# A change to a kernel

A Trainium2 kernel in raw Bass. Each change is traced through the code before it is run; then its result is given, and at the end why.

## The inputs

From the reference program:

~~~python
kernel_name = 'mk_recurrent_d2_jaxref_r4_da5a5f'
~~~

The reference program's inputs, by name, type and shape:

~~~text
L0_attn_x: float32 [8, 512, 256]
L0_attn_Wq: float32 [256, 1024]
L0_attn_Wk: float32 [256, 1024]
L0_attn_Wv: float32 [256, 1024]
L0_attn_Wo: float32 [1024, 256]
L0_attn_bo: float32 [256]
L0_ffn_w_gate: int32 [768, 256]
L0_ffn_w_up: int32 [768, 256]
L0_ffn_w_down: int32 [256, 768]
L1_attn_wq: float32 [256, 256]
L1_attn_bq: float32 [256]
L1_attn_wk: float32 [256, 256]
L1_attn_bk_: float32 [256]
L1_attn_wv: float32 [256, 256]
L1_attn_bv: float32 [256]
L1_attn_wo: float32 [256, 256]
L1_attn_bo: float32 [256]
L1_ffn_w1: float32 [8, 256, 704]
L1_ffn_w3: float32 [8, 256, 704]
L1_ffn_w2: float32 [8, 704, 256]
~~~

## The kernel

This version passes the check below. Parts that the changes do not touch are left out, as marked.

~~~python
from contextlib import ExitStack
import numpy as np
import concourse.bass as bass
from concourse import mybir
from concourse.alu_op_type import AluOpType as ALU
ACT = mybir.ActivationFunctionType
AXX = mybir.AxisListType.X
F32 = mybir.dt.float32
F32R = mybir.dt.float32r
BF16 = mybir.dt.bfloat16
I32 = mybir.dt.int32
P = 128
B, T, C = 8, 512, 256
NT = T // P
NC = C // P
# ... lines 16 to 22 left out
H1, D1 = 16, 16
NG1 = 4
# ... lines 25 to 29 left out
S3 = 3 * D1
# ... lines 31 to 44 left out
    def sb(self, name, shape, dt=F32):
        return self.ctx.enter_context(self.nc.sbuf_tensor(name, shape, dt))
    def ps(self, name, shape, dt=F32):
        return self.ctx.enter_context(self.nc.psum_tensor(name, shape, dt))
    def sem(self, name):
        return self.ctx.enter_context(self.nc.semaphore(name))
def setup_constants(nc, m, c):
    c.ident = m.sb("ident", [P, P])
# ... lines 53 to 69 left out
    c.wq_hi = m.sb("wq_hi", [P, NC, NP0 * PC0], F32R)
    c.wq_lo = m.sb("wq_lo", [P, NC, NP0 * PC0], F32R)
# ... lines 72 to 78 left out
    c.rope = m.sb("rope", [P, NT, 3, D0 // 2])
    c.bo = m.sb("bo", [P, C])
# ... lines 81 to 168 left out
def layer0(nc, m, c, io):
    with ExitStack() as ctx:
        t = Mem(nc, ctx)
        x = t.sb("x", [P, 2 * NT, C])
        xn = t.sb("xn", [P, NT, C])
# ... lines 174 to 182 left out
        qs = t.sb("qs", [P, 2, T], F32R)
# ... lines 184 to 211 left out
        proj_done = t.sem("proj_done")
# ... lines 213 to 232 left out
        so_done = t.sem("so_done")
        mul_done = t.sem("mul_done")
        stats1_done = t.sem("stats1_done")
        SLOT = (3, 0, 3, 0)
        FOUR = (3, 0, 1, 2)
        HALF = (slice(0, D0), slice(D0, 2 * D0))
# ... lines 239 to 242 left out
        with nc.Block() as block:
# ... lines 244 to 305 left out
                def project(hp, i, bank):
                    cols = bass.ds(hp * PC0, PC0)
                    for k in range(NC):
                        xh, xl = (a[:, k, i * P:(i + 1) * P] for a in (xt_hi, xt_lo))
                        pe.matmul(w[:, bank, 0:PC0], xh, c.wq_hi[:, k, cols], start=(k == 0), stop=False)
                        pe.matmul(w[:, bank, 0:PC0], xh, c.wq_lo[:, k, cols], start=False, stop=False)
                        mm = pe.matmul(w[:, bank, 0:PC0], xl, c.wq_hi[:, k, cols], start=False, stop=(k == NC - 1))
                    mm.then_inc(proj_done, 1)
# ... lines 314 to 415 left out
                def out_project(i, pairs):
                    for k in pairs:
                        oh, ol = (a[:, k, i * P:(i + 1) * P] for a in (ho_hi, ho_lo))
                        pe.matmul(w[:, FOUR[i], 0:C], oh, c.wo_hi[:, k, :], start=(k == 0), stop=False)
                        pe.matmul(w[:, FOUR[i], 0:C], oh, c.wo_lo[:, k, :], start=False, stop=False)
                        mm = pe.matmul(w[:, FOUR[i], 0:C], ol, c.wo_hi[:, k, :], start=False, stop=(k == NP0 - 1))
                    if NP0 - 1 in pairs:
                        mm.then_inc(wo_done, 1)
# ... lines 424 to 483 left out
                def take_v(n, hp, i, bank):
                    act.wait_ge(proj_done, NT * n + i + 1)
                    act.copy(v_ring[:, hp % 4 * NT + i, :], w[:, bank, 4 * D0:PC0]).then_inc(v_done, 1)
# ... lines 487 to 675 left out
            def _(pool):
# ... lines 677 to 719 left out
                pool.sem_inc(qk_turned, 1)
                pool.sem_inc(av_done, 1)
                pool.sem_inc(o_lo_done, 1)
                for i in range(NT):
# ... lines 724 to 729 stand in the diff
        r1, r3 = (t.sb(f"raw{n}", [P, NC, width]) for n, width in ((1, FP1), (3, FM1)))
        r2 = t.sb("raw2", [P, NF1, C])
        w1h, w1l = ((first, t.sb(n, [P, NC, FP1], F32R)) for first, n in ((c.w1h0, "w1h1"), (c.w1l0, "w1l1")))
        w3h, w3l = (tuple(t.sb(f"{n}{u}", [P, NC, FM1], F32R) for u in range(2)) for n in ("w3h", "w3l"))
        w2h, w2l = ((first, t.sb(n, [P, NF1, C], F32R)) for first, n in ((c.w2h0, "w2h1"), (c.w2l0, "w2l1")))
        hh, hl = (t.sb(n, [P, NF1, T], F32R) for n in ("hh", "hl"))
        sg_hid = t.sb("sg_hid", [P, 2, 2, T])
        sg, hid = sg_hid[:, 0], sg_hid[:, 1]
        SPLIT = 3
# ... lines 739 to 745 stand in the diff
        shift = t.sb("shift1", [P, B * NT])
# ... lines 747 to 777 left out
        a_bias_in = t.sem("a_bias_in")
# ... lines 779 to 787 stand in the diff
            return slice(FR1, P) if f == NF1 - 1 else slice(0, P)
        with nc.Block() as block:
            @block.sync
            def _(sp):
# ... lines 792 to 811 left out
                def store(e):
                    for i in range(NT):
                        sp.wait_ge(g_done, NT * e + i + 1)
                        dst = io.gate1.rearrange("b (e k) c -> e b k c", e=E1)[bass.ds(e, 1), 2 * i:2 * i + 2]
                        sp.dma_start(dst.rearrange("o b k c -> (o b) k c"), go[:, i, :]).then_inc(g_stored, 16)
                for b in range(B):
                    sp.dma_start(xa[b], io.x1[b].rearrange("(t p) c -> p t c", p=P)).then_inc(x_in[b], 16)
                    if b == B // 2 - 1:
# ... lines 820 to 826 stand in the diff
                sp.wait_ge(xt_lo_done, NC * B)
                sp.dma_start(io.xt1_lo, c.xt1_lo[:].bitcast(F32)).then_inc(xt_stored, 16)
# ... lines 829 to 833 left out
                sp.dma_start(r1[:], io.wqkv1.rearrange("(c p) n -> p c n", p=P)).then_inc(a_w_in, 16)
                sp.wait_ge(hi2, E1)
                sp.wait_ge(lo2, E1)
# ... lines 837 to 842 stand in the diff
                pool.memset(c.sel[2 * S3:P], 0.0).then_inc(sel_set, 1)
                pool.wait_ge(sel_set, 1)
                for row in (0, 2):
                    for e in range(2):
# ... lines 847 to 858 stand in the diff
                        pool.tensor_tensor(hl[:, f, :], hid[:, f % 2, :], hh[:, f, :].bitcast(F32),
                                           ALU.subtract).then_inc(hid_lo_done, 1)
            @block.scalar
            def _(act):
# ... lines 863 to 910 left out
                for b in range(B):
# ... lines 912 to 920 left out
                    if b == SPLIT:
                        act.wait_ge(w13_in, 48)
                        act.copy(w1h[0][:], r1[:]).then_inc(hi13, 1)
                        act.copy(w3h[0][:], r3[:]).then_inc(hi13, 1)
                turned_hi(B - 1)
                act.wait_ge(w2_in, 48)
# ... lines 927 to 932 stand in the diff
                    if part < 2:
                        dve.wait_ge(hi13, 2 * e + part + 1)
                        hi, lo, raw = ((w1h, w1l, r1), (w3h, w3l, r3))[part]
                        dve.tensor_tensor(lo[u][:], raw[:], hi[u][:].bitcast(F32), ALU.subtract).then_inc(lo13, 1)
                    else:
                        dve.wait_ge(hi2, e + 1)
                        dve.tensor_tensor(w2l[u][:], r2[:], w2h[u][:].bitcast(F32), ALU.subtract).then_inc(lo2, 1)
                def split_attention(part):
                    dve.wait_ge(a_hi_done, part + 1)
# ... lines 942 to 949 stand in the diff
                        dve.tensor_tensor(c.w2l0[:, 0:NC, :], r2[:, 0:NC, :], c.w2h0[:, 0:NC, :].bitcast(F32), ALU.subtract).then_inc(a_lo_done, 1)
# ... lines 951 to 996 left out
                turned_lo(B - 1)
# ... lines 998 to 1009 stand in the diff
                    return xt[:, k, :].rearrange("p (b e k) -> p b e k", b=B, e=E1)[:, :, bass.ds(e, 1), :].rearrange("p b o k -> p b (o k)")
                def ffn(e, u):
                    pe.wait_ge(hi13, 2 * e + 2)
                    pe.wait_ge(lo13, 2 * e + 2)
                    for f in range(NF1):
                        cols = slice(f * P, (f + 1) * P)
# ... lines 1016 to 1047 left out
                for b in range(B):
# ... lines 1049 to 1052 left out
                    for k in range(NC):
                        for i in range(NT):
                            mm = pe.transpose(dn[:, b % 2 * NC + k, i * P:(i + 1) * P], xn[:, b % 2, i, k * P:(k + 1) * P], c.ident[:])
# ... lines 1056 to 1090 stand in the diff
        pt = t.sb("pt1", [P, 2, HG, NT, T])
        nm = t.sb("nm", [P, 2, NT, HG])
        sn = t.sb("sn", [P, NT, 4, 2 * D1], F32R)
        ou = t.sb("ou", [P, T])
        inv = t.sb("inv", [P, NT, HG, 1])
        on = t.sb("on", [P, NT, C])
        ot_hi, ot_lo = (t.sb(n, [P, NC, T], F32R) for n in ("ot_hi", "ot_lo"))
# ... lines 1098 to 1101 left out
        pn = t.ps("pn", [P, 512])
        w = t.ps("w1a", [P, 2, 512])
        sn_hi_done = t.sem("a_sn_hi_done")
        xs_in = t.sem("a_xs_in")
        xg_in = t.sem("a_xg_in")
        x_stored = t.sem("a_x_stored")
        x_done = t.sem("a_x_done")
# ... lines 1109 to 1125 stand in the diff
        av_done = t.sem("a_av_done")
# ... lines 1127 to 1131 left out
        ot_hi_done = t.sem("a_ot_hi_done")
        ot_lo_done = t.sem("a_ot_lo_done")
# ... lines 1134 to 1142 stand in the diff
                def load_xs(b):
                    sp.dma_start(xs_hi[:].bitcast(F32), io.xt1_hi[:, :, bass.ds(b * T, T)]).then_inc(xs_in, 16)
                    sp.dma_start(xs_lo[:].bitcast(F32), io.xt1_lo[:, :, bass.ds(b * T, T)]).then_inc(xs_in, 16)
                def load_xg(b):
                    for dst, src in ((x1, io.x1), (g1, io.gate1)):
                        sp.dma_start(dst[:], src[bass.ds(b, 1)].rearrange("o (t p) c -> p (o t) c", p=P)).then_inc(xg_in, 16)
                def store(b):
# ... lines 1150 to 1185 stand in the diff
                        if i == 0:
                            pool.wait_ge(xg_in, 32 * b + 32)
# ... lines 1188 to 1238 stand in the diff
                              start=True, stop=True).then_inc(st_done, 1)
# ... lines 1240 to 1249 left out
                def turn_n(q):
                    pe.wait_ge(sn_done, q + 1)
                    if not isinstance(q, int) or q > 3:
                        pe.wait_ge(on_done, q - 2)
                    for i in range(NT):
                        mm = pe.transpose(pn[:, i * P:(i + 1) * P], sn[:, i].rearrange("p a b -> p (a b)").bitcast(F32), c.ident[:])
# ... lines 1256 to 1274 stand in the diff
                        oh, ol = (a[:, k, i * P:(i + 1) * P] for a in (ot_hi, ot_lo))
                        pe.matmul(w[:, i % 2, 0:C], oh, wo_hi[:, k, :], start=(k == 0), stop=False)
                        pe.matmul(w[:, i % 2, 0:C], oh, wo_lo[:, k, :], start=False, stop=False)
                        mm = pe.matmul(w[:, i % 2, 0:C], ol, wo_hi[:, k, :], start=False, stop=(k == NC - 1))
                    mm.then_inc(out_done, 1)
                def group(b, g, first=False, last=False):
# ... lines 1281 to 1287 stand in the diff
                                score(q + 1, (g + 1) % NG1, h + 1, i)
# ... lines 1289 to 1333 stand in the diff
                    for g in range(NG1):
                        group(b, g, first=b == 0, last=b == B - 1)
                q = NG1 * B - 1
# ... lines 1337 to 1346 left out
            def _(dve):
# ... lines 1348 to 1352 left out
                def split_n(q, g):
# ... lines 1354 to 1357 left out
                    dve.wait_ge(sn_hi_done, q + 1)
# ... lines 1359 to 1366 stand in the diff
                    dve.reciprocal(inv[:], v[:, :, :, D1:D1 + 1]).then_inc(inv_done, 1)
# ... lines 1368 to 1382 stand in the diff
                    dve.tensor_tensor(so[:, i % 2, :], w[:, i % 2, 0:C], bo[:], ALU.add).then_inc(so_done, 1)
                def group(b, g, first=False, last=False):
# ... lines 1385 to 1391 stand in the diff
                        for i in range(NT):
                            if h < HG - 1 and more1:
# ... lines 1394 to 1421 stand in the diff
                take_n(0, 0)
                for b in range(B):
                    for g in range(NG1):
# ... lines 1425 to 1431 stand in the diff
            def _(act):
# ... lines 1433 to 1494 stand in the diff
                for q in (NG1 * B - 2, NG1 * B - 1):
# ... lines 1496 to 1498 left out
def program(nc, io):
    with ExitStack() as ctx:
# ... lines 1501 to 1503 left out
        with ExitStack() as inner:
            m0 = Mem(nc, inner)
            load_layer0(nc, m0, c, io)
# ... lines 1507 to 1518 stand in the diff
            experts(nc, c, io)
        attention1(nc, c, io)
def kernel(**inputs):
# ... lines 1522 to 1527 left out
    arrays = {
# ... lines 1529 to 1531 left out
        "bo0": a["L0_attn_bo"],
        "wg0": a["L0_ffn_w_gate"].T,
        "wu0": a["L0_ffn_w_up"].T,
# ... lines 1535 to 1541 stand in the diff
        "w3": a["L1_ffn_w3"],
        "w2": a["L1_ffn_w2"],
    }
    nc = bacc.Bacc("TRN2", target_bir_lowering=False, num_devices=1)
# ... lines 1546 to 1557 stand in the diff
    return r.results[0]["out_dram"]
~~~

## The check

Each version is built for the chip and then run in the instruction-level simulator with its race detector on. The run must end, and the outputs must be finite and agree with the reference within bounds. A version can fail by a data race, a semaphore race, a deadlock, NaN or inf, wrong values, a read of memory that it has not written, or a refusal by the build. The simulator fills memory that was never written with NaN and refuses most reads of bytes that still belong to an earlier tile.

## Change 1, to the kernel above

~~~diff
--- before.py
+++ after.py
@@ -724,6 +724,29 @@
                     rotate(0, i)
                 for b in range(B):
                     row(b, last=b == B - 1)
+def project_z(pe, c, n, s, out, xs):
+    cols = slice(s * C + n % 2 * P, s * C + n % 2 * P + P)
+    for k in range(NC):
+        pe.matmul(out, c.w1h0[:, k, cols], xs[0][:, k, :], start=(k == 0), stop=False)
+        pe.matmul(out, c.w1h0[:, k, cols], xs[1][:, k, :], start=False, stop=False)
+        mm = pe.matmul(out, c.w1l0[:, k, cols], xs[0][:, k, :], start=False, stop=(k == NC - 1))
+    mm.then_inc(c.z_done, 1)
+def round_z(act, c, n, s, src):
+    act.wait_ge(c.z_done, 2 * n + s + 1)
+    if n > 0:
+        act.wait_ge(c.z_stored, 96 * n)
+    act.activation(c.zt[:, 0, s, :], src, ACT.Identity, bias=c.bz[:, 2 * s + n % 2:2 * s + n % 2 + 1], scale=1.0).then_inc(c.zt_hi_done, 1)
+def rest_z(dve, c, n, s, src):
+    dve.wait_ge(c.zt_hi_done, 2 * n + s + 1)
+    dve.scalar_tensor_tensor(out=c.zt[:, 1, s, :], in0=src, scalar=c.bz[:, 2 * s + n % 2:2 * s + n % 2 + 1],
+                             in1=c.zt[:, 0, s, :].bitcast(F32), op0=ALU.add, op1=ALU.subtract).then_inc(c.zt_lo_done, 1)
+def store_z(sp, c, io, n):
+    for s, parts in enumerate(((0, 1, 0), (0, 0, 1))):
+        sp.wait_ge(c.zt_hi_done, 2 * n + s + 1)
+        sp.wait_ge(c.zt_lo_done, 2 * n + s + 1)
+        for r, part in enumerate(parts):
+            dst = io.z1[n % 2, s].rearrange("h (r d) t -> h r d t", d=D1)[:, r]
+            sp.dma_start(dst, c.zt[:, part, s, :].bitcast(F32)).then_inc(c.z_stored, 16)
 def experts(nc, c, io):
     with ExitStack() as ctx:
         t = Mem(nc, ctx)
@@ -739,7 +762,7 @@
         rows = [h[:].bitcast(F32).rearrange("p f t -> p (f t)")[:, r * NT * C:(r + 1) * NT * C] for h in (hh, hl) for r in range(3)]
         rows += [sg_hid[:, r].rearrange("p s t -> p (s t)") for r in range(2)]
         xa = [r.rearrange("p (t c) -> p t c", c=C) for r in rows]
-        xn = c.qn[:].rearrange("p t n -> p (t n)")[:, 0:2 * NT * C].rearrange("p (r t n) -> p r t n", r=2, t=NT)
+        xn = c.zt[:].bitcast(F32).rearrange("p l w n -> p (l w n)").rearrange("p (r t n) -> p r t n", r=2, t=NT)
         aggr = t.sb("aggr1", [P, B * NT, 2])
         dev = t.sb("dev1", [P, B * NT])
         rstd = t.sb("rstd1", [P, B * NT])
@@ -779,9 +802,6 @@
         a_bias_done = t.sem("a_bias_done")
         a_hi_done = t.sem("a_hi_done")
         a_lo_done = t.sem("a_lo_done")
-        a_proj_done = t.sem("a0_proj_done")
-        a_qn_done = t.sem("a0_qn_done")
-        own_set = t.sem("own_set")
         sel_set = t.sem("sel_set")
         GU1 = 2 * NF1 - 1
         def rows_of(f):
@@ -820,7 +840,8 @@
                         load13(0)
                 load2(0)
                 load(1)
-                sp.dma_start(c.bqkv1[:], io.bqkv1.partition_broadcast(P)).then_inc(a_bias_in, 16)
+                sp.dma_start(c.bz[:], io.bz1).then_inc(a_bias_in, 16)
+                sp.dma_start(c.bv1[:], io.bv1.partition_broadcast(P)).then_inc(a_bias_in, 16)
                 sp.dma_start(c.bo1[:], io.bo1.partition_broadcast(P)).then_inc(a_bias_in, 16)
                 sp.wait_ge(xt_hi_done, NC * B)
                 sp.dma_start(io.xt1_hi, c.xt1_hi[:].bitcast(F32)).then_inc(xt_stored, 16)
@@ -837,6 +858,7 @@
                 sp.dma_start(r2[:, 0:NC, :], io.wo1.rearrange("(c p) n -> p c n", p=P)).then_inc(a_w_in, 16)
                 store(E1 - 2)
                 store(E1 - 1)
+                store_z(sp, c, io, 0)
                 sp.wait_ge(xt_stored, 32)
             @block.gpsimd
             def _(pool):
@@ -847,12 +869,6 @@
                         pool.affine_select(out=c.sel[2 * S3:P, e, :], in_=c.sel[2 * S3:P, e, :], compare_op=ALU.not_equal, fill=1.0,
                                            base=-(row + e), pattern=[[0, T]], channel_multiplier=1).then_inc(sel_set, 1)
                     pool.wait_ge(sel_set, 3 + row)
-                pool.memset(c.own[:], 1.0).then_inc(own_set, 1)
-                pool.wait_ge(own_set, 1)
-                for e, (base, sign) in enumerate(((S3 - 1, -1), (-S3, 1))):
-                    pool.affine_select(out=c.own[:, e:e + 1], in_=c.own[:, e:e + 1], compare_op=ALU.is_ge, fill=0.0,
-                                       base=base, pattern=[[0, 1]], channel_multiplier=sign).then_inc(own_set, 1)
-                pool.wait_ge(own_set, 3)
                 for e in range(E1):
                     for f in range(NF1 - 1):
                         pool.wait_ge(hid_hi_done, NF1 * e + f + 1)
@@ -927,6 +943,9 @@
                 act.copy(w2h[0][:], r2[:]).then_inc(hi2, 1)
                 for e in range(E1):
                     ffn(e, e % 2, last=e == E1 - 1)
+                act.wait_ge(a_bias_done, 1)
+                for s in range(2):
+                    round_z(act, c, 0, s, w[:, s, :])
             @block.vector
             def _(dve):
                 def split(e, u, part):
@@ -942,8 +961,8 @@
                     if part == 0:
                         dve.scalar_tensor_tensor(out=c.w1l0[:, :, 0:C], in0=r1[:, :, 0:C], scalar=0.25,
                                                  in1=c.w1h0[:, :, 0:C].bitcast(F32), op0=ALU.mult, op1=ALU.subtract).then_inc(a_lo_done, 1)
-                        dve.wait_ge(a_bias_in, 32)
-                        dve.tensor_scalar(c.bqkv1[:, 0:C], c.bqkv1[:, 0:C], 0.25, None, ALU.mult).then_inc(a_bias_done, 1)
+                        dve.wait_ge(a_bias_in, 48)
+                        dve.tensor_scalar(c.bz[:, 0:2], c.bz[:, 0:2], 0.25, None, ALU.mult).then_inc(a_bias_done, 1)
                     elif part == 1:
                         dve.tensor_tensor(c.w1l0[:, :, C:], r1[:, :, C:], c.w1h0[:, :, C:].bitcast(F32), ALU.subtract).then_inc(a_lo_done, 1)
                     else:
@@ -998,12 +1017,8 @@
                 split(0, 0, 2)
                 for e in range(E1):
                     ffn(e, e % 2, last=e == E1 - 1)
-                dve.wait_ge(a_bias_done, 1)
-                for i in range(NT):
-                    for j, (at, width) in enumerate(((0, 2 * C), (2 * C, C))):
-                        dve.wait_ge(a_proj_done, 2 * i + j + 1)
-                        dve.tensor_tensor(c.qn[:, i, at:at + width], w[:, (2 * i + j) % 4, 0:width], c.bqkv1[:, at:at + width],
-                                          ALU.add).then_inc(a_qn_done, 1)
+                for s in range(2):
+                    rest_z(dve, c, 0, s, w[:, s, :])
             @block.tensor
             def _(pe):
                 def tokens(xt, k, e):
@@ -1056,35 +1071,22 @@
                         mm.then_inc(xn_turned, 1)
                 pe.wait_ge(xt_hi_done, NC * B)
                 pe.wait_ge(xt_lo_done, NC * B)
-                def project0(i):
-                    for j, (at, width) in enumerate(((0, 2 * C), (2 * C, C))):
-                        if i > 1:
-                            pe.wait_ge(a_qn_done, 2 * i + j - 3)
-                        out = w[:, (2 * i + j) % 4, 0:width]
-                        for k in range(NC):
-                            xh, xl = (a[:, k, i * P:(i + 1) * P] for a in (c.xt1_hi, c.xt1_lo))
-                            cols = slice(at, at + width)
-                            pe.matmul(out, xh, c.w1h0[:, k, cols], start=(k == 0), stop=False)
-                            pe.matmul(out, xh, c.w1l0[:, k, cols], start=False, stop=False)
-                            mm = pe.matmul(out, xl, c.w1h0[:, k, cols], start=False, stop=(k == NC - 1))
-                        mm.then_inc(a_proj_done, 1)
                 for e in range(E1):
                     ffn(e, e % 2)
                 pe.wait_ge(a_hi_done, 2)
                 pe.wait_ge(a_lo_done, 2)
-                for i in range(NT):
-                    project0(i)
+                for s in range(2):
+                    project_z(pe, c, 0, s, w[:, s, :], (c.xt1_hi[:, :, 0:T], c.xt1_lo[:, :, 0:T]))
 def attention1(nc, c, io):
     HG = H1 // NG1
     with ExitStack() as ctx:
         t = Mem(nc, ctx)
         wq_hi, wq_lo, wo_hi, wo_lo = c.w1h0, c.w1l0, c.w2h0, c.w2l0
-        qn, bqkv, bo, own, sel = c.qn, c.bqkv1, c.bo1, c.own, c.sel
+        bv, bo, sel = c.bv1, c.bo1, c.sel
         xs_hi, xs_lo = (t.sb(n, [P, NC, T], F32R) for n in ("xs_hi", "xs_lo"))
         x1 = t.sb("x1_sb", [P, NT, C])
         g1 = t.sb("g1_sb", [P, NT, C])
-        zq = t.sb("zq1", [P, NT, HG, 3, D1], F32R)
-        zk = t.sb("zk1", [P, NT, HG, 3, D1], F32R)
+        vn = t.sb("vn", [P, NT, C])
         qb = t.sb("qb", [P, NG1, 2, T], F32R)
         kb = t.sb("kb", [P, NG1, HG, T], F32R)
         vs = t.sb("vs", [P, NT, H1, 2 * D1])
@@ -1109,17 +1111,17 @@
         zs_set = t.sem("a_zs_set")
         sel_copied = t.sem("a_sel_copied")
         vs_set = t.sem("a_vs_set")
-        proj_done = t.sem("a_proj_done")
-        qn_done = t.sem("a_qn_done")
-        z_hi_done = t.sem("a_z_hi_done")
-        z_lo_done = t.sem("a_z_lo_done")
-        z_turned = t.sem("a_z_turned")
-        stack_done = t.sem("a_stack_done")
+        kz_dve = t.sem("a_kz_dve")
+        kz_pool = t.sem("a_kz_pool")
+        vp_done = t.sem("a_vp_done")
+        vn_done = t.sem("a_vn_done")
+        stack_in = t.sem("a_stack_in")
         s_done = t.sem("a_s_done")
         max_done = t.sem("a_max_done")
         sn_done = t.sem("a_sn_done")
         n_turned = t.sem("a_n_turned")
-        n_done = t.sem("a_n_done")
+        n_dve = t.sem("a_n_dve")
+        n_act = t.sem("a_n_act")
         st_done = t.sem("a_st_done")
         exp_done = t.sem("a_exp_done")
         vs_done = t.sem("a_vs_done")
@@ -1134,9 +1136,9 @@
         out_done = t.sem("a_out_done")
         so_done = t.sem("a_so_done")
         mul_done = t.sem("a_mul_done")
-        TURNS = ((0, 0), (0, 1), (0, 3), (1, 1))
-        STACKS = ((0, 0), (0, 1), (0, 3), (1, 0), (1, 1), (1, 2))
-        PROJECTIONS = ((1, 3), (2, 0), (2, 2), (2, 3))
+        Z_PE, Z_ACT, Z_DVE = ((0, 2), (2, 0)), ((0, 3), (2, 1)), ((1, 1), (2, 2))
+        V_PE, V_DVE = ((1, 0), (1, 3), (2, 1), (2, 3)), ((1, 1), (2, 0), (2, 2), (3, 0))
+        O_PE, O_DVE = ((0, 2), (1, 1), (2, 0), (2, 3)), ((0, 3), (1, 2), (2, 1), (3, 0))
         with nc.Block() as block:
             @block.sync
             def _(sp):
@@ -1150,36 +1152,57 @@
                     sp.wait_ge(x_done, NT * b + NT + 2)
                     sp.dma_start(io.out[bass.ds(b, 1)].rearrange("o (t p) c -> p (o t) c", p=P), x1[:]).then_inc(x_stored, 16)
                     sp.wait_ge(x_stored, 16 * b + 16)
-                load_xs(1)
+                def load_stacks(q):
+                    n, g = q // 2, q % NG1
+                    sp.wait_ge(c.z_stored, 96 * n + 96)
+                    if q < NG1:
+                        sp.wait_ge(kz_pool, g + 1)
+                    else:
+                        sp.wait_ge(st_done, 16 * (q - NG1) + 16)
+                    zq, zk = (io.z1[n % 2, s, g % 2 * HG:(g % 2 + 1) * HG].rearrange("(a e) r t -> e r a t", e=2) for s in range(2))
+                    for e in range(2):
+                        rows = slice(e * S3, (e + 1) * S3)
+                        sp.dma_start(qb[rows, g].bitcast(F32), zq[e]).then_inc(stack_in, 16)
+                        sp.dma_start(kb[rows, g].rearrange("p (a e) t -> p e a t", e=2)[:, e].bitcast(F32), zk[e]).then_inc(stack_in, 16)
+                def store_half(b, u):
+                    if b > 0:
+                        sp.wait_ge(stack_in, 64 * (NG1 * (b - 1) + 2 * u + 2))
+                    store_z(sp, c, io, 2 * b + u)
+                sp.wait_ge(kz_dve, 1)
+                load_stacks(0)
+                load_xs(0)
+                load_stacks(1)
                 sp.wait_ge(c.g_stored, 16 * NT * E1)
                 load_xg(0)
-                for b in range(B - 2):
-                    sp.wait_ge(proj_done, 2 * NT * b + 4 * NT)
-                    load_xs(b + 2)
-                    store(b)
-                    load_xg(b + 1)
-                store(B - 2)
-                load_xg(B - 1)
+                store_half(0, 1)
+                load_stacks(2)
+                load_stacks(3)
+                sp.wait_ge(vp_done, NT)
+                load_xs(1)
+                for b in range(B):
+                    if b < B - 1:
+                        store_half(b + 1, 0)
+                        load_stacks(NG1 * (b + 1))
+                        load_stacks(NG1 * (b + 1) + 1)
+                        store_half(b + 1, 1)
+                        load_stacks(NG1 * (b + 1) + 2)
+                        if b < B - 2:
+                            load_xs(b + 2)
+                        load_stacks(NG1 * (b + 1) + 3)
+                    if b > 0:
+                        store(b - 1)
+                        load_xg(b)
                 store(B - 1)
             @block.gpsimd
             def _(pool):
                 pool.sem_inc(x_done, 2)
-                pool.sem_inc(proj_done, 2 * NT)
-                pool.sem_inc(qn_done, 2 * NT)
+                pool.memset(kb[0:2 * S3, 0, HG // 2:HG].bitcast(F32), 0.0).then_inc(kz_pool, 1)
+                for g in range(1, NG1):
+                    pool.memset(kb[0:2 * S3, g].bitcast(F32), 0.0).then_inc(kz_pool, 1)
                 pool.memset(sn[:].bitcast(F32), 0.0).then_inc(zs_set, 1)
                 pool.memset(vs[:], 0.0).then_inc(vs_set, 1)
                 pool.wait_ge(vs_set, 1)
                 pool.memset(vs[:, :, :, D1:D1 + 1], 1.0).then_inc(vs_set, 1)
-                def split_z(b, g):
-                    q = NG1 * b + g
-                    src = qn[:, :, g * HG * D1:(g + 1) * HG * D1]
-                    pool.wait_ge(z_hi_done, 4 * q + 2)
-                    pool.tensor_tensor(zq[:, :, :, 1, :], src.rearrange("p t (h d) -> p t h d", d=D1),
-                                       zq[:, :, :, 0, :].bitcast(F32), ALU.subtract).then_inc(z_lo_done, 1)
-                    pool.wait_ge(z_hi_done, 4 * q + 4)
-                    ks = qn[:, :, C + g * HG * D1:C + (g + 1) * HG * D1]
-                    pool.tensor_tensor(zk[:, :, :, 2, :], ks.rearrange("p t (h d) -> p t h d", d=D1),
-                                       zk[:, :, :, 0, :].bitcast(F32), ALU.subtract).then_inc(z_lo_done, 1)
                 def finish(b):
                     for i in range(NT):
                         pool.wait_ge(so_done, NT * b + i + 1)
@@ -1188,51 +1211,49 @@
                         pool.tensor_tensor(so[:, i % 2, :], so[:, i % 2, :], g1[:, i, :], ALU.mult).then_inc(mul_done, 1)
                         pool.wait_ge(mul_done, NT * b + i + 1)
                         pool.tensor_tensor(x1[:, i, :], x1[:, i, :], so[:, i % 2, :], ALU.add).then_inc(x_done, 1)
-                def row(b, first=False, last=False):
-                    for g in range(NG1):
-                        if not (last and g > 0):
-                            split_z(b + (g + 3) // NG1, (g + 3) % NG1)
-                        if g == 2 and not first:
-                            finish(b - 1)
-                for g in range(3):
-                    split_z(0, g)
                 for b in range(B):
-                    row(b, first=b == 0, last=b == B - 1)
-                finish(B - 1)
+                    finish(b)
             @block.tensor
             def _(pe):
-                def project(b, i):
-                    for j, (at, width) in enumerate(((0, 2 * C), (2 * C, C))):
-                        if i > 0:
-                            pe.wait_ge(qn_done, 2 * NT * b + 2 * i - 1 + j)
-                        else:
-                            pe.wait_ge(stack_done, 6 * (NG1 * b - 1) + 4 + 2 * j)
-                        for k in range(NC):
-                            xh, xl = (a[:, k, i * P:(i + 1) * P] for a in (xs_hi, xs_lo))
-                            cols = slice(at, at + width)
-                            pe.matmul(w[:, j, 0:width], xh, wq_hi[:, k, cols], start=(k == 0), stop=False)
-                            pe.matmul(w[:, j, 0:width], xh, wq_lo[:, k, cols], start=False, stop=False)
-                            mm = pe.matmul(w[:, j, 0:width], xl, wq_hi[:, k, cols], start=False, stop=(k == NC - 1))
-                        mm.then_inc(proj_done, 1)
-                def turn_z(q, j, bank_read):
-                    if j == 0:
-                        pe.wait_ge(z_hi_done, 4 * q + 4)
-                        pe.wait_ge(z_lo_done, 2 * q + 2)
-                    pe.wait_ge(bank_read[0], bank_read[1])
-                    for i in range(NT):
-                        src = (zq, zk)[j // 2][:, i, j % 2 * 2:j % 2 * 2 + 2].rearrange("p h s d -> p (h s d)")
-                        mm = pe.transpose(w[0:2 * S3, j % 2, i * P:(i + 1) * P], src.bitcast(F32), c.ident[:])
-                    mm.then_inc(z_turned, 1)
+                def project_half(b, u, s):
+                    bank = w[:, s, :]
+                    if s == 0:
+                        pe.wait_ge(xs_in, 32 * b + 32)
+                    if b == 0:
+                        pe.wait_ge(vn_done, NT // 2 + s + 1)
+                    elif u == 1 and b == 1:
+                        pe.wait_ge(vn_done, NT * b + NT // 2 + s + 1)
+                    elif u == 1:
+                        pe.wait_ge(ot_lo_done, NC * (b - 2) + s + 1)
+                    elif b < 3:
+                        pe.wait_ge(c.zt_lo_done, 2 * (2 * b - 1) + s + 1)
+                    else:
+                        pe.wait_ge(so_done, NT * (b - 3) + NT // 2 + s + 1)
+                    project_z(pe, c, 2 * b + u, s, bank, (xs_hi, xs_lo))
+                def project_v(b, i):
+                    if i > 1:
+                        pe.wait_ge(vn_done, NT * b + i - 1)
+                    elif b > 0:
+                        pe.wait_ge(c.zt_lo_done, 4 * b + i + 1)
+                    else:
+                        pe.wait_ge(xs_in, 32)
+                    for k in range(NC):
+                        xh, xl = (a[:, k, i * P:(i + 1) * P] for a in (xs_hi, xs_lo))
+                        pe.matmul(w[:, i % 2, 0:C], xh, wq_hi[:, k, 2 * C:], start=(k == 0), stop=False)
+                        pe.matmul(w[:, i % 2, 0:C], xh, wq_lo[:, k, 2 * C:], start=False, stop=False)
+                        mm = pe.matmul(w[:, i % 2, 0:C], xl, wq_hi[:, k, 2 * C:], start=False, stop=(k == NC - 1))
+                    mm.then_inc(vp_done, 1)
                 def score(q, g, h, i):
-                    if h < 2 and i == 0:
-                        pe.wait_ge(stack_done, 6 * q + (3 if h == 0 else 6))
+                    if h == 0 and i == 0:
+                        pe.wait_ge(stack_in, 64 * q + 64)
                     n = 16 * q + 4 * h + i
                     pe.wait_ge(max_done, n)
                     pe.matmul(ps[:, i % 2, :], qb[0:2 * S3, g, h // 2, i * P:(i + 1) * P], kb[0:2 * S3, g, h, :],
                               start=True, stop=True).then_inc(s_done, 1)
                 def score_t(q, g, h, i):
                     if h == 0 and i == 0:
-                        pe.wait_ge(n_done, 2 * q + 2)
+                        pe.wait_ge(n_dve, q + 1)
+                        pe.wait_ge(n_act, q + 1)
                     n = 16 * q + 4 * h + i
                     pe.wait_ge(exp_done, n)
                     pe.matmul(pst[:, i % 2, :], kb[:, g, h, i * P:(i + 1) * P], qb[:, g, h // 2, :],
@@ -1256,19 +1277,26 @@
                     mm.then_inc(n_turned, 1)
                 def turn_o(q, n_turns):
                     pe.wait_ge(ou_done, q + 1)
-                    pe.wait_ge(n_done, 2 * n_turns)
+                    pe.wait_ge(n_dve, n_turns)
+                    pe.wait_ge(n_act, n_turns)
                     for i in range(NT):
                         mm = pe.transpose(pn[:, i * P:(i + 1) * P], ou[:, i * P:(i + 1) * P], c.ident[:])
                     mm.then_inc(o_turned, 1)
                 def turn_on(b, k):
                     if k == 0:
                         pe.wait_ge(on_done, NG1 * b + NG1)
+                    if b < B - 2:
+                        pe.wait_ge(vn_done, NT * (b + 2) + NT // 2 + k + 1)
+                    else:
+                        pe.wait_ge(so_done, NT * (b - 1) + NT // 2 + k + 1)
                     for i in range(NT):
                         mm = pe.transpose(w[:, k, i * P:(i + 1) * P], on[:, i, k * P:(k + 1) * P], c.ident[:])
                     mm.then_inc(on_turned, 1)
                 def out_project(b, i):
                     if i < 2:
                         pe.wait_ge(ot_lo_done, NC * b + NC)
+                        if b < B - 2:
+                            pe.wait_ge(c.zt_lo_done, 4 * (b + 2) + 2 + i + 1)
                     else:
                         pe.wait_ge(so_done, NT * b + i - 1)
                     for k in range(NC):
@@ -1281,7 +1309,6 @@
                     q = NG1 * b + g
                     more1, more2 = (not (last and g + n >= NG1) for n in (1, 2))
                     back1, back2 = (not (first and g < n) for n in (1, 2))
-                    projects = g == 1 and not last
                     for h in range(HG):
                         for i in range(NT):
                             if h < HG - 1 and more1:
@@ -1289,45 +1316,27 @@
                             elif h == HG - 1 and more2:
                                 score(q + 2, (g + 2) % NG1, 0, i)
                             score_t(q, g, h, i)
-                            if (h, i) in TURNS and more2:
-                                j = TURNS.index((h, i))
-                                if j < 2 and g == 2 and not first:
-                                    bank_read = (ot_lo_done, NC * b)
-                                elif j < 2 and g == 3 and not first:
-                                    bank_read = (so_done, NT * b)
-                                else:
-                                    bank_read = (stack_done, 6 * (q + 2) + (-2, 0, 1, 2)[j])
-                                turn_z(q + 2, j, bank_read)
-                            if (h, i) in PROJECTIONS and projects:
-                                if (h, i) == PROJECTIONS[0]:
-                                    pe.wait_ge(xs_in, 32 * b + 32)
-                                    pe.wait_ge(z_lo_done, 2 * q + 6)
-                                project(b + 1, PROJECTIONS.index((h, i)))
+                            if g % 2 == 0 and (h, i) in Z_PE and not last:
+                                project_half(b + 1, g // 2, Z_PE.index((h, i)))
+                            if g == 1 and (h, i) in V_PE and not last:
+                                project_v(b + 1, V_PE.index((h, i)))
+                            if g == 3 and (h, i) in O_PE and not first:
+                                out_project(b - 1, O_PE.index((h, i)))
                             if h == 1 and i == 2 and back2:
                                 turn_o(q - 2, q + 1)
-                            if h == HG - 1:
-                                if i == 1 and more1:
-                                    turn_n(q + 1)
-                                if g == 1 and not first and i >= 2:
-                                    if last:
-                                        pe.wait_ge(stack_done, 6 * (q + 2) + 3 + i)
-                                    else:
-                                        pe.wait_ge(qn_done, 2 * NT * (b + 1) + 5 + i)
-                                    turn_on(b - 1, i - 2)
-                                if g == 2 and not first:
-                                    if i < 2 and not last:
-                                        pe.wait_ge(stack_done, 6 * (q + 2) + 5 + i)
-                                    out_project(b - 1, i)
+                            if h == HG - 1 and i == 1 and more1:
+                                turn_n(q + 1)
+                            if h == HG - 1 and g == 1 and not first and i >= 2:
+                                turn_on(b - 1, i - 2)
                         if back1:
                             weigh(q - 1, (g + 3) % NG1, h, b + 1 if g else b)
-                for j in range(4):
-                    turn_z(0, j, (qn_done, 2 * NT) if j < 2 else (stack_done, j - 1))
                 for n in range(HG + 1):
                     for i in range(NT):
                         score(n // HG, n // HG, n % HG, i)
-                        if n < 2 and i % 2:
-                            j = 2 * n + i // 2
-                            turn_z(1, j, (stack_done, 6 + (-2, 0, 1, 2)[j]))
+                        if n == 1:
+                            project_v(0, i)
+                        if n == 2 and i % 2:
+                            project_half(0, 1, i // 2)
                 pe.wait_ge(sel_copied, NG1)
                 turn_n(0)
                 for b in range(B):
@@ -1359,8 +1368,7 @@
                     dve.tensor_tensor(sn[:, :, 0:2, 2:4], v, sn[:, :, 0:2, 0:2].bitcast(F32), ALU.subtract).then_inc(sn_done, 1)
                 def take_n(q, g):
                     dve.wait_ge(n_turned, q + 1)
-                    for a in range(2):
-                        dve.tensor_copy(qb[2 * S3:P, g, a, :], pn[2 * D1 * a:2 * D1 * (a + 1), :]).then_inc(n_done, 1)
+                    dve.tensor_copy(qb[2 * S3:P, g, 0, :], pn[0:2 * D1, :]).then_inc(n_dve, 1)
                 def take_o(q, g):
                     dve.wait_ge(o_turned, q + 1)
                     v = pn[:].rearrange("p (t h d) -> p t h d", t=NT, h=HG)
@@ -1368,15 +1376,14 @@
                     dve.wait_ge(inv_done, q + 1)
                     dve.tensor_tensor(on[:, :, g * HG * D1:(g + 1) * HG * D1].rearrange("p t (h d) -> p t h d", h=HG),
                                       v[:, :, :, 0:D1], inv[:].to_broadcast([P, NT, HG, D1]), ALU.mult).then_inc(on_done, 1)
-                def take_proj(b, i):
-                    for j, (at, width) in enumerate(((0, 2 * C), (2 * C, C))):
-                        dve.wait_ge(proj_done, 2 * NT * b + 2 * i + j + 1)
-                        dve.tensor_tensor(qn[:, i, at:at + width], w[:, j, 0:width], bqkv[:, at:at + width],
-                                          ALU.add).then_inc(qn_done, 1)
-                def split_ot(b):
-                    for k in range(NC):
-                        dve.wait_ge(ot_hi_done, NC * b + k + 1)
-                        dve.tensor_tensor(ot_lo[:, k, :], w[:, k, :], ot_hi[:, k, :].bitcast(F32), ALU.subtract).then_inc(ot_lo_done, 1)
+                def take_v(b, i):
+                    dve.wait_ge(vp_done, NT * b + i + 1)
+                    if b > 0:
+                        dve.wait_ge(vs_done, b)
+                    dve.tensor_tensor(vn[:, i, :], w[:, i % 2, 0:C], bv[:], ALU.add).then_inc(vn_done, 1)
+                def split_ot(b, k):
+                    dve.wait_ge(ot_hi_done, NC * b + k + 1)
+                    dve.tensor_tensor(ot_lo[:, k, :], w[:, k, :], ot_hi[:, k, :].bitcast(F32), ALU.subtract).then_inc(ot_lo_done, 1)
                 def take_out(b, i):
                     dve.wait_ge(out_done, NT * b + i + 1)
                     dve.wait_ge(x_done, NT * b + i + 1)
@@ -1385,7 +1392,6 @@
                     q = NG1 * b + g
                     more1, more2 = (not (last and g + n >= NG1) for n in (1, 2))
                     back2 = not (first and g < 2)
-                    projects = g == 1 and not last
                     for h in range(HG):
                         if h == HG - 1 and more1:
                             split_n(q + 1, g + 1)
@@ -1394,28 +1400,29 @@
                                 maximum(q + 1, g + 1, h + 1, i)
                             elif h == HG - 1 and more2:
                                 maximum(q + 2, g, 0, i)
-                            if (h, i) in PROJECTIONS and projects:
-                                if (h, i) == PROJECTIONS[0]:
-                                    dve.wait_ge(vs_done, b + 1)
-                                    dve.wait_ge(z_lo_done, 2 * q + 6)
-                                take_proj(b + 1, PROJECTIONS.index((h, i)))
+                            if g == 2 and h == 0 and i < NC and not first:
+                                split_ot(b - 1, i)
+                            if g % 2 == 0 and (h, i) in Z_DVE and not last:
+                                s = Z_DVE.index((h, i))
+                                rest_z(dve, c, 2 * (b + 1) + g // 2, s, w[:, s, :])
+                            if g == 1 and (h, i) in V_DVE and not last:
+                                take_v(b + 1, V_DVE.index((h, i)))
+                            if g == 3 and (h, i) in O_DVE and not first:
+                                take_out(b - 1, O_DVE.index((h, i)))
                             if h == 1 and i == 3 and back2:
                                 take_o(q - 2, (g + 2) % NG1)
-                            if h == HG - 1:
-                                if i == 1 and more1:
-                                    take_n(q + 1, (g + 1) % NG1)
-                                if g == 1 and not first and i == 3:
-                                    split_ot(b - 1)
-                                if g == 2 and not first:
-                                    take_out(b - 1, i)
+                            if h == HG - 1 and i == 1 and more1:
+                                take_n(q + 1, (g + 1) % NG1)
+                dve.memset(kb[0:2 * S3, 0, 0:HG // 2].bitcast(F32), 0.0).then_inc(kz_dve, 1)
                 dve.memset(inv[:], 0.0).then_inc(max_done, 1)
-                for g in range(NG1):
-                    dve.tensor_copy(kb[2 * S3:P, g].rearrange("p (a e) t -> p a e t", e=2),
-                                    sel[2 * S3:P].unsqueeze(1).to_broadcast([P - 2 * S3, 2, 2, T])).then_inc(sel_copied, 1)
                 dve.wait_ge(zs_set, 1)
                 for h in range(HG):
                     for i in range(NT):
                         maximum(0, 0, h, i)
+                        if h == 1:
+                            take_v(0, i)
+                        if h == 3 and i < 2:
+                            rest_z(dve, c, 1, i, w[:, i, :])
                 split_n(0, 0)
                 for i in range(NT):
                     maximum(1, 1, 0, i)
@@ -1425,7 +1432,8 @@
                         group(b, g, first=b == 0, last=b == B - 1)
                 for q in (NG1 * B - 2, NG1 * B - 1):
                     take_o(q, q % NG1)
-                split_ot(B - 1)
+                for k in range(NC):
+                    split_ot(B - 1, k)
                 for i in range(NT):
                     take_out(B - 1, i)
             @block.scalar
@@ -1433,62 +1441,51 @@
                 def exps(q, g, h, i):
                     act.wait_ge(st_done, 16 * q + 4 * h + i + 1)
                     act.activation(pt[:, g % 2, h, i, :], pst[:, i % 2, :], ACT.Exp).then_inc(exp_done, 1)
-                def split_z(b, g):
-                    q = NG1 * b + g
-                    if g == 0:
-                        act.wait_ge(qn_done, 2 * NT * b + 2 * NT)
-                    act.wait_ge(z_turned, 4 * q)
-                    qs = qn[:, :, g * HG * D1:(g + 1) * HG * D1].rearrange("p t (h d) -> p t h d", d=D1)
-                    for j in (0, 2):
-                        act.copy(zq[:, :, :, j, :], qs).then_inc(z_hi_done, 1)
-                    ks = qn[:, :, C + g * HG * D1:C + (g + 1) * HG * D1].rearrange("p t (h d) -> p t h d", d=D1)
-                    for j in (0, 1):
-                        act.copy(zk[:, :, :, j, :], ks).then_inc(z_hi_done, 1)
-                def take_stack(q, g, j):
-                    rows = slice(0, 2 * S3)
-                    if j < 2:
-                        act.wait_ge(z_turned, 4 * q + j + 1)
-                        act.copy(qb[rows, g, j, :], w[rows, j, :]).then_inc(stack_done, 1)
-                    else:
-                        h = j - 2
-                        act.wait_ge(z_turned, 4 * q + 3 + h // 2)
-                        act.mul(kb[rows, g, h, :], w[rows, h // 2, :], own[rows, h % 2:h % 2 + 1]).then_inc(stack_done, 1)
+                def take_n(q, g):
+                    act.wait_ge(n_turned, q + 1)
+                    act.copy(qb[2 * S3:P, g, 1, :], pn[2 * D1:4 * D1, :]).then_inc(n_act, 1)
                 def take_o(q):
                     act.wait_ge(av_done, q + 1)
                     act.wait_ge(o_turned, q)
                     act.copy(ou[:], po[:]).then_inc(ou_done, 1)
                 def pass_v(b):
-                    act.wait_ge(qn_done, 2 * NT * b + 2 * NT)
+                    act.wait_ge(vn_done, NT * b + NT)
                     act.wait_ge(av_done, NG1 * b)
-                    act.copy(vs[:, :, :, 0:D1], qn[:, :, 2 * C:].rearrange("p t (h d) -> p t h d", d=D1)).then_inc(vs_done, 1)
+                    act.copy(vs[:, :, :, 0:D1], vn[:].rearrange("p t (h d) -> p t h d", d=D1)).then_inc(vs_done, 1)
                 def turn_on(b, k):
                     act.wait_ge(on_turned, NC * b + k + 1)
                     act.copy(ot_hi[:, k, :], w[:, k, :]).then_inc(ot_hi_done, 1)
                 def group(b, g, first=False, last=False):
                     q = NG1 * b + g
-                    more2, more3 = (not (last and g + n >= NG1) for n in (2, 3))
+                    more1 = not (last and g + 1 >= NG1)
                     back2 = not (first and g < 2)
                     for h in range(HG):
                         if h == 0 and g == 1 and not first:
                             pass_v(b)
-                        if h == HG - 1 and more3:
-                            split_z(b + (g + 3) // NG1, (g + 3) % NG1)
                         for i in range(NT):
                             exps(q, g, h, i)
                             if h == 0 and i == 0 and back2:
                                 take_o(q - 2)
-                            if (h, i) in STACKS and more2:
-                                take_stack(q + 2, (g + 2) % NG1, STACKS.index((h, i)))
+                            if g % 2 == 0 and (h, i) in Z_ACT and not last:
+                                s = Z_ACT.index((h, i))
+                                round_z(act, c, 2 * (b + 1) + g // 2, s, w[:, s, :])
+                            if h == HG - 1 and i == 1 and more1:
+                                take_n(q + 1, (g + 1) % NG1)
                             if h == HG - 1 and g == 1 and not first and i >= 2:
                                 turn_on(b - 1, i - 2)
+                def pick(g):
+                    act.copy(kb[2 * S3:P, g].rearrange("p (a e) t -> p a e t", e=2),
+                             sel[2 * S3:P].unsqueeze(1).to_broadcast([P - 2 * S3, 2, 2, T])).then_inc(sel_copied, 1)
+                pick(0)
+                pick(1)
                 act.wait_ge(vs_set, 2)
+                pass_v(0)
+                for s in range(2):
+                    round_z(act, c, 1, s, w[:, s, :])
+                pick(2)
+                pick(3)
                 act.copy(ou[:, 0:1], c.ident[:, 0:1]).then_inc(exp_done, 1)
-                for g in range(2):
-                    split_z(0, g)
-                    for j in range(6):
-                        take_stack(g, g, j)
-                split_z(0, 2)
-                pass_v(0)
+                take_n(0, 0)
                 for b in range(B):
                     for g in range(NG1):
                         group(b, g, first=b == 0, last=b == B - 1)
@@ -1507,12 +1504,16 @@
             layer0(nc, m0, c, io)
         c.w1h0, c.w1l0 = (m.sb(n, [P, NC, FP1], F32R) for n in ("w1h0", "w1l0"))
         c.w2h0, c.w2l0 = (m.sb(n, [P, NF1, C], F32R) for n in ("w2h0", "w2l0"))
-        c.qn = m.sb("qn", [P, NT, 3 * C])
-        c.bqkv1 = m.sb("bqkv1", [P, 3 * C])
+        c.zt = m.sb("zt", [P, 2, 2, T], F32R)
+        c.bz = m.sb("bz", [P, 4])
+        c.bv1 = m.sb("bv1", [P, C])
         c.bo1 = m.sb("bo1_sb", [P, C])
-        c.own = m.sb("own", [P, 2])
         c.sel = m.sb("sel", [P, 2, T])
         c.g_stored = m.sem("g_stored")
+        c.z_done = m.sem("z_done")
+        c.zt_hi_done = m.sem("zt_hi_done")
+        c.zt_lo_done = m.sem("zt_lo_done")
+        c.z_stored = m.sem("z_stored")
         with ExitStack() as inner:
             m1 = Mem(nc, inner)
             c.xt1_hi, c.xt1_lo = (m1.sb(n, [P, NC, B * T], F32R) for n in ("xt1_hi", "xt1_lo"))
@@ -1535,7 +1536,8 @@
         "wd0": a["L0_ffn_w_down"].T,
         "rope": rope_tables(),
         "wqkv1": np.concatenate([a["L1_attn_wq"].T, a["L1_attn_wk"].T, a["L1_attn_wv"].T], 1),
-        "bqkv1": np.concatenate([a["L1_attn_bq"], a["L1_attn_bk_"], a["L1_attn_bv"]]),
+        "bz1": np.concatenate([a["L1_attn_bq"], a["L1_attn_bk_"]]).reshape(4, P).T,
+        "bv1": a["L1_attn_bv"],
         "wo1": a["L1_attn_wo"].T,
         "bo1": a["L1_attn_bo"],
         "w1": a["L1_ffn_w1"],
@@ -1546,12 +1548,13 @@
     io = Names()
     arrays = {"in_" + k: np.ascontiguousarray(v) for k, v in arrays.items()}
     aps = {k: nc.dram_tensor(k, v.shape, mybir.dt.from_np(v.dtype), kind="ExternalInput").ap() for k, v in arrays.items()}
-    (io.x, io.wqkv0, io.wo0, io.bo0, io.wg0, io.wu0, io.wd0, io.rope, io.wqkv1, io.bqkv1, io.wo1, io.bo1,
+    (io.x, io.wqkv0, io.wo0, io.bo0, io.wg0, io.wu0, io.wd0, io.rope, io.wqkv1, io.bz1, io.bv1, io.wo1, io.bo1,
      io.w1, io.w3, io.w2) = aps.values()
     io.x1 = nc.dram_tensor("x1_scratch", (B, T, C), F32, kind="Internal").ap()
     io.gate1 = nc.dram_tensor("gate1_scratch", (B, T, C), F32, kind="Internal").ap()
     io.xt1_hi = nc.dram_tensor("xt1_hi_scratch", (P, NC, B * T), F32, kind="Internal").ap()
     io.xt1_lo = nc.dram_tensor("xt1_lo_scratch", (P, NC, B * T), F32, kind="Internal").ap()
+    io.z1 = nc.dram_tensor("z1_scratch", (2, 2, H1 // 2, S3, T), F32, kind="Internal").ap()
     io.out = nc.dram_tensor("out_dram", (B, T, C), F32, kind="ExternalOutput").ap()
     program(nc, io)
     r = run_bass_kernel_spmd(nc, [arrays], core_ids=[0])
~~~

### Trace

1. The diff, hunk by hunk.
- New helpers `project_z`, `round_z`, `rest_z`, `store_z`: PSUM bank `s`, `c.zt`, `c.bz`, DRAM `io.z1`, semaphores `z_done`, `zt_hi_done`, `zt_lo_done`, `z_stored`.
- Experts: `xn` moves from `c.qn` onto `c.zt`; `own` goes; the bias loads become `bz`, `bv1`, `bo1`; half 0 of batch 0 is projected in banks 0 and 1 of `w`.
- Attention buffers: `zq`, `zk` go, `vn` comes; `kb` gets zeroed by DVE and Pool.
- SP: `load_stacks`, `store_half`, a new order, `stack_in`.
- Pool: `split_z` goes. PE: `project_half`, `project_v`, new bank waits. DVE: `take_v`, `rest_z`, one half of `take_n`. ACT: `round_z`, the other half of `take_n`, `pick`.
- Program: allocations, inputs and the DRAM scratch.

2. Space and shapes. Removed per partition: `qn` 12288, `bqkv1` 3072, `own` 8, `zq`+`zk` 6144 bytes. Added: `zt` 8192, `bz` 16, `bv1` 1024, `vn` 4096. The total falls. `xn` needs 2·4·256 = 2048 floats, and `zt` has 2·2·512 = 2048.

3. Is the layout through DRAM right? `dst` is (8,16,512), 65536 elements, and `zt[:, part, s, :]` is [128,512], the same count in head-major order. For q, `n = q // 2` and `g % 2 * HG` pick the group's four heads; `(a e) -> e r a t` gives (48,2,512) per parity, equal to `qb[rows, g]`. The parts (0,1,0) and (0,0,1) give hi,lo,hi against hi,hi,lo, as the removed `zq` and `zk` did. `kb` takes head 2a+e only on rows 48e..48e+47; the other rows stay zero from the memsets, which replaces `own`.

4. Biases. `reshape(4, P).T` gives columns q0,q1,k0,k1, and the index `2 * s + n % 2` matches. DVE waits for 48, three DMAs, scales columns 0:2, and ACT waits `a_bias_done`. The first `rest_z` waits for ACT's increment, so the scale is visible. One PSUM input per DVE instruction, so the operands are legal.

5. Reuse of `zt` from `xn`. ACT writes `zt` after `z_done >= 1`, whose matmul follows all transposes of `xn` on the PE, and matmuls complete in order. For later n, `z_stored >= 96 * n` covers all 6·16 per half; store n cannot start before that wait, so its increments cannot fill the count.

6. Banks of `w`, opening. `project_v(0,2)` waits `vn_done` 1, and (0,3) waits 2. `project_half(0,1,s)` waits 3+s. DVE issues `take_v(0,i)` at h=1 and `rest_z(1,i)` at h=3; PE issues the halves at n=2. ACT runs `pass_v(0)` at `vn_done` 4, then `round_z(1,s)` at `z_done` 3+s. No cycle appears.

7. Banks, middle trip b=1. `project_half(2,0,s)` waits `zt_lo_done` 7+s, the reads of n=3. `project_v(2,i)` waits 9+i for i < 2. `turn_on(0,k)` waits `vn_done` 11+k. `project_half(2,1,s)` waits `ot_lo_done` 1+s. `out_project(0,i)` waits `zt_lo_done` 11+i for i < 2. Next, `project_half(3,0,s)` waits `so_done` 3+s. For b=7, `turn_on(6,k)` waits `so_done` 23+k. Each names the bank's preceding last reader.

8. `take_n` is split: DVE reads `pn[0:32]`, ACT `pn[32:64]`, possibly together in one bank. The Trainium skill's PSUM page says that different quadrants of one bank may be accessed together; these are quadrants 0 and 1. `turn_o` and `score_t` wait for both counters before the bank or the rows are reused.

9. `vn` and `xs`. `take_v(b+1)` waits `vs_done >= b+1`, and `pass_v(b)` supplies it in the same group at h=0. `load_xs(1)` follows `store_half(0,1)`, which waited for `zt_hi_done` 4, hence `z_done` 4. `load_xs(b+2)` follows `store_half(b+1,1)` likewise. Both are closed.

10. SP progress. Stack 4 waits `st_done` 16, needed by `score(4)` at the end of group 2. Stack 7 waits 64 and is needed at the end of group 5. `store(0)` needs group 7. The sequence is live.

11. Does `stack_in` identify which stack has arrived? Each `load_stacks` issues four DMAs of +16. SP runs `load_stacks(0)`, `load_xs(0)`, `load_stacks(1)`. The second call waits for `z_stored >= 96` (already true) and `kz_pool >= 2` (a Pool memset). Neither waits for `stack_in` 64. So up to 128 may be arriving while PE waits `stack_in, 64 * q + 64` = 64. Two completed q=1 DMAs plus two q=0 DMAs also make 64, with `kb[48:96, 0]` still not written by its own DMA.

12. Does an order on one queue close this? The DMA page of the Trainium skill says that completion is not FIFO per issuing engine, and that two in-flight DMAs sharing a semaphore can let a wait pass early. All eight are on SP, and no line between them waits for `stack_in`.

13. Does the steady state close it? Stack q+1 is released by `st_done` of group q-3, while `score(q)` waits for `64 * q + 64` at the end of group q-2. Stack q+1 may be in flight at that wait, so it stays open. Likewise `store_half(1, 0)` waits `stack_in` 128 after stacks 2 and 3 are issued; their increments may stand in for a read of `io.z1[0]` that the store then overwrites. By contrast, the `x1` loads of the experts use one semaphore each, `x_in[b]`, and `x_stored` is waited for after every store.

14. Weighing. Arithmetic, banks, space and liveness hold where printed. The unresolved fault is `stack_in`: its first wait for 64 can be met by different DMA increments, and the stale operand read is the consequence of the same hole. The race detector is expected to report the semaphore ambiguity first. Some doubt remains over how it treats DMAs of one queue, and over the values, which would probably come out right in a simulated order.

Verdict before the run: it fails with a semaphore race (chance of passing: 38 in 100).

### Result

The version failed with a semaphore race.

~~~text
SemaphoreRace: PE (I-21414) waits for semaphore $213 a_stack_in >= 64, which can be met by SP (I-20852) (incremented it to 16), SP (I-20853) (incremented it to 32), SP (I-20854) (incremented it to 48), SP (I-20855) (incremented it to 64) and also by SP (I-20860) (incremented it to 80), SP (I-20861) (incremented it to 96), SP (I-20862) (incremented it to 112), SP (I-20863) (incremented it to 128): on hardware the wait may pass after either.
~~~

## Trying a fix

Steps 11 and 13 found this fault: PE's wait `a_stack_in >= 64` can be met by I-20852 to I-20855 of `load_stacks(0)` (16 to 64) or by I-20860 to I-20863 of `load_stacks(1)` (80 to 128). Four semaphores, one per `g`, separate them; the waits in `store_half` need them too.

~~~diff
--- before.py
+++ after.py
@@ -1116,5 +1116,5 @@
         vp_done = t.sem("a_vp_done")
         vn_done = t.sem("a_vn_done")
-        stack_in = t.sem("a_stack_in")
+        stack_in = tuple(t.sem(f"a_stack_in{g}") for g in range(NG1))
         s_done = t.sem("a_s_done")
         max_done = t.sem("a_max_done")
@@ -1163,9 +1163,10 @@
                     for e in range(2):
                         rows = slice(e * S3, (e + 1) * S3)
-                        sp.dma_start(qb[rows, g].bitcast(F32), zq[e]).then_inc(stack_in, 16)
-                        sp.dma_start(kb[rows, g].rearrange("p (a e) t -> p e a t", e=2)[:, e].bitcast(F32), zk[e]).then_inc(stack_in, 16)
+                        sp.dma_start(qb[rows, g].bitcast(F32), zq[e]).then_inc(stack_in[g], 16)
+                        sp.dma_start(kb[rows, g].rearrange("p (a e) t -> p e a t", e=2)[:, e].bitcast(F32), zk[e]).then_inc(stack_in[g], 16)
                 def store_half(b, u):
                     if b > 0:
-                        sp.wait_ge(stack_in, 64 * (NG1 * (b - 1) + 2 * u + 2))
+                        sp.wait_ge(stack_in[2 * u], 64 * b)
+                        sp.wait_ge(stack_in[2 * u + 1], 64 * b)
                     store_z(sp, c, io, 2 * b + u)
                 sp.wait_ge(kz_dve, 1)
@@ -1246,5 +1247,5 @@
                 def score(q, g, h, i):
                     if h == 0 and i == 0:
-                        pe.wait_ge(stack_in, 64 * q + 64)
+                        pe.wait_ge(stack_in[g], 64 * (q // NG1) + 64)
                     n = 16 * q + 4 * h + i
                     pe.wait_ge(max_done, n)
~~~

Stack q+4 is the next user of `stack_in[g]`, and its load waits for `st_done` at 16q+16, which follows PE's wait for stack q. In `store_half`, 64b is everything issued so far on each of the two semaphores. Three more semaphores are needed; from number 213 the printed ones suggest room below 256. The counts of `z_stored`, `xs_in` and the bank waits recount cleanly, though a fault in a left-out line could still show. Chance of passing: 83 in 100.

The patched version passed the check.

The run confirms that the first four DMAs and the next four no longer share a count, and that three more semaphores fit; the patched version was not run on a chip. The patch cures the fault and gives up no printed overlap: SP still issues stacks ahead. The two new waits in `store_half` were not tested apart from the rest, so the run does not prove that they are needed. By the printed code, PE waits for the same stacks before it projects the half that `store_half` then stores, so with the four semaphores that order already holds without them.

## Why change 1 failed

The rule comes from the Trainium skill's DMA page and agrees with the message: completion is not FIFO per issuing engine, and DMAs in flight on one semaphore can fill each other's count. Before the change the stacks were ACT copies counted by `stack_done`, one engine's increments in program order.

A chip can be harmed too: scores could read parts of `qb` or `kb` not yet landed. Wrong values were not run.

The trace in hindsight. The forecast before the first run was right for the right cause; steps 11 and 12 decided it.

Step 9 is false at one trip: "`pass_v(b)` supplies it in the same group at h=0". For b = 0 the call stands under `not first`, so `pass_v(0)` in ACT's prologue supplies `vs_done` 1; the closure still holds.

Step 13's second hole, `store_half(1, 0)` waiting for 128 after stacks 2 and 3 are issued, is closed in the patched version, where it waits for 64 on `stack_in[0]` and on `stack_in[1]`. No message names that hole. Step 14's doubt about DMAs of one queue is settled: the checker does not take their issue order as an order of their increments. The values of the failing version remain not run.

To carry over. When a change issues several groups of DMAs ahead on one semaphore, check for each wait that every increment of a later group is ordered after that wait, or after the increments that the wait counts; issue from one queue does not order the completions.
